# A change to a kernel

A Trainium2 kernel in raw Bass. Each change is traced through the code before it is run; then its result is given, and at the end why.

## The inputs

From the reference program:

~~~python
kernel_name = 'mk_macaron_d1_jaxref_r8_08ded8'
~~~

The reference program's inputs, by name, type and shape:

~~~text
L0_attn_x: float32 [8, 512, 256]
L0_attn_w_q: float32 [256, 2048]
L0_attn_w_kv: float32 [256, 1024]
L0_attn_w_dense: float32 [2048, 256]
L0_ffn_sim_matrix: float32 [256, 16]
L0_ffn_gates: float32 [16]
L0_ffn_q_proj: float32 [16, 256, 128]
L0_ffn_k_proj: float32 [16, 256, 128]
L0_ffn_v_proj: float32 [16, 256, 128]
L0_ffn_o_proj: float32 [16, 128, 256]
~~~

## The kernel

This version passes the check below. Parts that the changes do not touch are left out, as marked.

~~~python
from contextlib import ExitStack
import concourse.bass as bass
from concourse import mybir
ALU = mybir.AluOpType
ACT = mybir.ActivationFunctionType
AX = mybir.AxisListType
F32 = mybir.dt.float32
F32R = mybir.dt.float32r
BF16 = mybir.dt.bfloat16
F16 = mybir.dt.float16
P = 128
B, SEQ, C = 8, 512, 256
CK = C // P
QT = SEQ // P
TILES = B * QT
E, H = 16, 128
HEADS, GROUPS, D = 16, 4, 128
# ... lines 18 to 31 left out
def reach(eng, sem, value):
    if not isinstance(value, int) or value > 0:
        eng.wait_ge(sem, value)
# ... lines 35 to 42 left out
class Constants:
    def __init__(self, nc, ctx, m):
        def sb(n, shape):
            return ctx.enter_context(nc.sbuf_tensor(n, shape, F32))
        def sem(n):
            return ctx.enter_context(nc.semaphore(n))
        self.m = m
        self.sim = sb("sim", [P, CK, E])
        self.sq = sb("sim_sq", [P, CK, E])
        self.norm = sb("sim_norm", [P, E])
        self.rnorm = sb("sim_rnorm", [P, E])
        self.simn = sb("sim_unit", [P, CK, E])
# ... lines 55 to 57 left out
        self.powered, self.unit = sem("sim_powered"), sem("sim_unit_ready")
        self.hi, self.lo = sem("sim_hi_ready"), sem("sim_lo_ready")
# ... lines 60 to 63 left out
    def fill(self, pool, ones):
# ... lines 65 to 67 left out
        pool.memset(m.ident[:], 0.0).then_inc(filled, 1)
        pool.memset(m.ident_bf[:], 0.0).then_inc(filled, 1)
        pool.memset(m.mask[:], 0.0).then_inc(filled, 1)
        pool.iota(m.rank_i[:], pattern=[[-1, E]], base=E, channel_multiplier=0).then_inc(filled, 1)
        pool.wait_ge(filled, 6)
        for ident in (m.ident, m.ident_bf):
            pool.affine_select(out=ident[:], in_=ident[:], compare_op=ALU.not_equal, fill=1.0, base=0,
                               pattern=[[-1, P]], channel_multiplier=1).then_inc(filled, 1)
        pool.affine_select(out=m.mask[:], in_=m.mask[:], compare_op=ALU.is_ge, fill=MASKED, base=0,
# ... lines 77 to 84 left out
    def sums(self, pe, sums, ones):
        pe.wait_ge(self.filled, 1)
        pe.wait_ge(self.squared, 1)
        for k in range(CK):
            last = pe.matmul(sums, ones, self.sq[:, k], start=(k == 0), stop=(k == CK - 1))
# ... lines 90 to 101 left out
    def units(self, dve):
        dve.wait_ge(self.powered, 1)
        for k in range(CK):
            last = dve.tensor_tensor(self.simn[:, k], self.sim[:, k], self.rnorm[:], ALU.mult)
        last.then_inc(self.unit, 1)
    def split_lo(self, dve):
        dve.wait_ge(self.unit, 1)
        dve.wait_ge(self.hi, CK)
        for k in range(CK):
            last = dve.tensor_tensor(self.m.simw[:, k, E:2 * E], self.simn[:, k], as_f32(self.m.simw[:, k, 0:E]),
                                     ALU.subtract)
        last.then_inc(self.lo, 1)
    def gate_exps(self, act):
        act.wait_ge(self.loaded, 32)
        act.activation(self.gate[:], self.gate[:], ACT.Exp, scale=-1.0).then_inc(self.gexp, 1)
    def split_hi(self, act):
        act.wait_ge(self.unit, 1)
        for k in range(CK):
            act.activation(self.m.simw[:, k, 0:E], self.simn[:, k], ACT.Copy).then_inc(self.hi, 1)
# ... lines 121 to 133 left out
def ffn(nc, m, name, const, sim_matrix, gates, q_proj, k_proj, v_proj, o_proj, x_in, out):
    with ExitStack() as ctx:
        def sb(n, shape, dt=F32):
            return ctx.enter_context(nc.sbuf_tensor(f"{name}_{n}", shape, dt))
        def ps(n):
            return ctx.enter_context(nc.psum_tensor(f"{name}_{n}", [P, 512], F32))
        def sem(n):
            return ctx.enter_context(nc.semaphore(f"{name}_{n}"))
        wm = sb("mix_weights", [P, E, 2, CK, QKV], F32R)
        wo = sb("out_weights", [P, OG, 2, 2 * C], F32R)
        stage_mix = nc.alloc_sbuf_tensor_at(f"{name}_mix_stage", [P, STAGE_MIX, CK * QKV], F32,
                                            offset=nc.sbuf_base - 4 * OG * 2 * 2 * C)
        stage_out = sb("out_stage", [P, STAGE_OUT, 2 * C])
# ... lines 147 to 150 left out
        y = sb("y", [P, 2, C])
        y_sq = sb("y_squares", [P, C])
# ... lines 153 to 155 left out
        yT = sb("yT", [P, 2, 2, C], F32R)
# ... lines 157 to 179 left out
        qT = sb("qT", [P, 2, P], F32R)
        kT = sb("kT", [P, QT, 2, P], F32R)
        v = sb("v", [P, QT, 2, H], F32R)
        s_max = sb("score_neg_max", [P, 1])
        s_bias = sb("score_bias", [P, 1])
        prob = sb("prob", [P, SEQ])
        p_sum = sb("prob_sum", [P, 1])
        p_rsum = sb("prob_rsum", [P, 1])
# ... lines 188 to 191 left out
        odd = sb("out_odd", [P, 2, C])
        ring = [ps(f"ring{i}") for i in range(RING)]
        tr = ps("transposes")
        sc = ps("scores")
        pt = ps("probs_av")
# ... lines 197 to 246 left out
        def _(sp):
            def load_x(sp, sem, t0, t1):
                sp.dma_start(m.x[:, t0:t1, :], x_rows[:, t0:t1, :]).then_inc(sem, 16)
            def load_mix(e):
# ... lines 251 to 254 left out
                dst = stage_mix[:, e % STAGE_MIX].rearrange("p (k n) -> p k n", k=CK)
# ... lines 256 to 294 left out
        def _(pe):
            def bank_free(T, i):
                p = i - RING
                if not inside(T, 2):
                    reach(pe, mix_done, E * T + p + 1)
# ... lines 300 to 310 left out
            def transpose_y(T, t):
                pe.wait_ge(y_done, T + 1)
                reach(pe, qk_lo, T - 2)
                if isinstance(T, int) and T == 1:
                    pe.wait_ge(yT_lo, 1)
                for k in range(CK):
                    last = pe.transpose(tr[:, k * P:(k + 1) * P], y[:, t % 2, k * P:(k + 1) * P], m.ident[:])
                last.then_inc(yT_tr, 1)
            def gate_dots(T, t):
                pe.wait_ge(yT_hi, T + 1)
                pe.wait_ge(yT_lo, T + 1)
                if const and isinstance(T, int) and T == 0:
                    pe.wait_ge(const.lo, 1)
                reach(pe, dot_read, T)
                for k in range(CK):
                    for half in range(2):
                        last = pe.matmul(sc[:, 0:2 * E], yT[:, t % 2, half, k * P:(k + 1) * P], m.simw[:, k],
                                         start=(k == 0 and half == 0), stop=(k == CK - 1 and half == 1))
                last.then_inc(dots_ready, 1)
            def mix(T, t, e):
# ... lines 331 to 336 left out
                bank = ring[mix_bank(T, e)]
                n = 0
                for k in range(CK):
                    for h, wh in ((0, 0), (1, 0), (0, 1)):
                        last = pe.matmul(bank[:, 0:QKV], yT[:, t % 2, h, k * P:(k + 1) * P], wm[:, e, wh, k],
                                         start=(n == 0), stop=(n == 3 * CK - 1))
                        n += 1
                last.then_inc(mix_ready, 1)
            def transpose_qk(T, t):
                pe.wait_ge(merged, 2 * T + 1)
                pe.wait_ge(yT_lo, (T + 3) if inside(T + 2, 0) else TILES)
                for i in range(2):
                    last = pe.transpose(tr[:, i * P:(i + 1) * P], qkv[:, i * H:(i + 1) * H], m.ident[:])
                last.then_inc(qk_tr, 1)
            def scores(T, t):
# ... lines 352 to 355 left out
                out_ap = sc[:, 0:n].rearrange("p (j k) -> p j k", k=P)
                for i, (h, kh) in enumerate(((0, 0), (1, 0), (0, 1))):
                    pe.matmul(out_ap, qT[:, h], kT[:, 0:t + 1, kh], start=(i == 0), stop=False)
                pe.matmul(sc[:, t * P:n], m.ident_bf[:], m.mask[:], start=False, stop=True).then_inc(scores_ready, 1)
            def transpose_probs(T, t):
                pe.wait_ge(exp_done, T + 1)
                reach(pe, av_done, T)
                for j in range(t + 1):
                    last = pe.transpose(pt[:, j * P:(j + 1) * P], prob[:, j * P:(j + 1) * P], m.ident[:])
                last.then_inc(pt_tr, 1)
            def attend(T, t):
                pe.wait_ge(pt_hi, T + 1)
                pe.wait_ge(pt_lo, T + 1)
                pe.wait_ge(v_lo, T + 1)
                for j in range(t + 1):
                    for half in range(2):
                        last = pe.matmul(pt[:, 0:2 * P], v[:, j, half], pT[:, j].rearrange("p h q -> p (h q)"),
                                         start=(j == 0 and half == 0), stop=(j == t and half == 1))
                last.then_inc(av_ready, 1)
            def project(T, t, g, bank):
# ... lines 376 to 380 left out
                for i, (h, wh) in enumerate(((0, 0), (1, 0), (0, 1))):
                    last = pe.matmul(bank[:], avT[:, t % 2, h], wo[:, g, wh], start=(i == 0), stop=(i == 2))
                last.then_inc(out_ready, 1)
            def slot(T, t):
                for e in range(E):
# ... lines 386 to 397 left out
                    if e == 6 and inside(T, 1):
                        scores(T - 1, (t + 3) % QT)
                    if e == 9 and inside(T, 1):
                        transpose_probs(T - 1, (t + 3) % QT)
                    if e == 12 and inside(T, 1):
                        attend(T - 1, (t + 3) % QT)
            if const:
                const.sums(pe, sc[:, 0:E], odd[:, 0, 0:P])
# ... lines 406 to 409 left out
        def _(dve):
# ... lines 411 to 416 left out
            def ln_aggregate(T, t):
                dve.wait_ge(stats_done, T + 1)
                reach(dve, var_done, T - 1)
                settle(dve)
                dve.bn_aggr(mv[:, t % 2], stats[:, t % 2]).then_inc(mv_done, 1)
            def ln_apply(T, t):
                dve.wait_ge(rstd_done, T + 1)
                reach(dve, yT_tr, T - 1)
                reach(dve, ss_done, T - 1)
                dve.tensor_scalar(y[:, t % 2], tile_of(m.x, T), mv[:, t % 2, 0:1], rstd[:, t % 2:t % 2 + 1],
                                  ALU.subtract, ALU.mult).then_inc(y_done, 1)
            def split_y(T, t):
                dve.wait_ge(yT_hi, T + 1)
                dve.tensor_tensor(yT[:, t % 2, 1], tr[:, 0:C], as_f32(yT[:, t % 2, 0]), ALU.subtract).then_inc(yT_lo, 1)
            def gate_dot(T, t):
                dve.wait_ge(dots_ready, T + 1)
                dve.tensor_copy(dot[:], sc[:, E:2 * E]).then_inc(logit_done, 1)
                dve.wait_ge(logit_done, 3 * T + 1)
                dve.tensor_tensor(dot[:], sc[:, 0:E], dot[:], ALU.add).then_inc(dot_read, 1)
            def gate_logit(T, t):
                dve.wait_ge(dot_read, T + 1)
                dve.wait_ge(rn_done, T + 1)
                reach(dve, pool_gate, 9 * T)
# ... lines 440 to 453 left out
            def gate_sum(T, t):
                dve.wait_ge(kept_done, T + 1)
                dve.tensor_reduce(g_sum[:], g_kept[:], AX.X, ALU.add).then_inc(logit_done, 1)
# ... lines 457 to 462 left out
            def sum_mix(T, t, e):
                into = acc[:, t % 2, e % 2]
                bank = ring[mix_bank(T, e)]
                if e == 0:
                    dve.wait_ge(w_done, T + 1)
                if e < 2:
                    reach(dve, merged, 2 * T - 2)
# ... lines 470 to 472 left out
                if e < 2:
                    dve.tensor_scalar(into, bank[:, 0:QKV], w[:, t, e:e + 1], None, ALU.mult).then_inc(mix_done, 1)
                else:
                    dve.scalar_tensor_tensor(into, bank[:, 0:QKV], w[:, t, e:e + 1], into,
                                             ALU.mult, ALU.add).then_inc(mix_done, 1)
            def sum_output(T, t, g, bank):
# ... lines 479 to 486 left out
                dve.scalar_tensor_tensor(x, bank[:, 0:C], wt[:, 2 * g:2 * g + 1], x, ALU.mult, ALU.add)
                if g == 0:
                    dve.tensor_scalar(odd[:, t % 2], bank[:, C:2 * C], wt[:, 1:2], None, ALU.mult).then_inc(out_done, 1)
                else:
                    dve.scalar_tensor_tensor(odd[:, t % 2], bank[:, C:2 * C], wt[:, 2 * g + 1:2 * g + 2], odd[:, t % 2],
                                             ALU.mult, ALU.add).then_inc(out_done, 1)
            def split_qk(T, t):
                dve.wait_ge(qk_hi, T + 1)
                dve.tensor_tensor(qT[:, 1], tr[:, 0:P], as_f32(qT[:, 0]), ALU.subtract)
                dve.tensor_tensor(kT[:, t, 1], tr[:, P:2 * P], as_f32(kT[:, t, 0]), ALU.subtract).then_inc(qk_lo, 1)
            def score_max(T, t):
                dve.wait_ge(scores_ready, T + 1)
                dve.tensor_reduce(s_max[:], sc[:, 0:(t + 1) * P], AX.X, ALU.max).then_inc(smax_done, 1)
                dve.wait_ge(smax_done, T + 1)
                dve.tensor_scalar(s_bias[:], s_max[:], -SCALE, None, ALU.mult).then_inc(sbias_done, 1)
            def split_probs(T, t):
                n = (t + 1) * P
                dve.wait_ge(pt_hi, T + 1)
                dve.tensor_tensor(pT[:, 0:t + 1, 1], pt[:, 0:n].rearrange("p (j q) -> p j q", q=P),
                                  as_f32(pT[:, 0:t + 1, 0]), ALU.subtract).then_inc(pt_lo, 1)
            def prob_rsum(T, t):
                dve.wait_ge(exp_done, T + 1)
                dve.reciprocal(p_rsum[:], p_sum[:]).then_inc(p_rsum_done, 1)
# ... lines 510 to 512 left out
            def sum_av(T, t):
                dve.wait_ge(av_ready, T + 1)
                dve.tensor_copy(av_half[:], pt[:, P:2 * P]).then_inc(av_half_done, 1)
                reach(dve, av_lo, T)
                dve.wait_ge(av_half_done, T + 1)
                dve.tensor_tensor(av[:], pt[:, 0:P], av_half[:], ALU.add).then_inc(av_done, 1)
            def split_weights(n):
                if n in ON_POOL:
                    return
                raw, hi, lo = weight_halves(n)
                hi_done(dve, n)
                dve.tensor_tensor(lo, raw, as_f32(hi), ALU.subtract).then_inc(w_lo, 1)
            def slot(T, t):
                nxt, prev, nn = (t + 1) % QT, (t + 3) % QT, (t + 2) % QT
                for e in range(E):
# ... lines 528 to 560 left out
                    if inside(T, 1):
                        if e == 4:
                            split_qk(T - 1, prev)
                        if e == 7:
                            score_max(T - 1, prev)
                        if e == 9:
                            prob_rsum(T - 1, prev)
                        if e == 10:
                            split_probs(T - 1, prev)
                        if e == 11:
                            output_weights(T - 1, prev)
                        if e == 13:
                            sum_av(T - 1, prev)
# ... lines 574 to 577 left out
            if const:
                const.copy_sums(dve, sc[:, 0:E])
# ... lines 580 to 602 left out
        def _(act):
            def y_squares(T, t):
                act.wait_ge(y_done, T + 1)
                reach(act, ss_min_done, T - 1)
                reach(act, ss_done, T)
                act.activation(y_sq[:], y[:, t % 2], ACT.Square, accum_out=y_ss[:, t % 2:t % 2 + 1]).then_inc(ss_done, 1)
            def split_y(T, t):
                act.wait_ge(yT_tr, T + 1)
                act.activation(yT[:, t % 2, 0], tr[:, 0:C], ACT.Copy).then_inc(yT_hi, 1)
            def split_qk(T, t):
                act.wait_ge(qk_tr, T + 1)
                act.activation(qT[:, 0], tr[:, 0:P], ACT.Copy)
                act.activation(kT[:, t, 0], tr[:, P:2 * P], ACT.Copy).then_inc(qk_hi, 1)
            def gate_exp(T, t):
                act.wait_ge(pool_gate, 9 * T + 3)
                reach(act, kept_done, T)
                act.activation(g_exp[:], gated[:], ACT.Exp, bias=neg_max[:, 0:1]).then_inc(g_exp_done, 1)
            def exponentials(T, t):
# ... lines 621 to 623 left out
                reach(act, p_rsum_done, T)
                act.activation(prob[:, 0:n], sc[:, 0:n], ACT.Exp, bias=s_bias[:, 0:1], scale=SCALE,
                               accum_out=p_sum[:, 0:1]).then_inc(exp_done, 1)
            def split_probs(T, t):
                n = (t + 1) * P
                act.wait_ge(pt_tr, T + 1)
                act.activation(pT[:, 0:t + 1, 0], pt[:, 0:n].rearrange("p (j q) -> p j q", q=P), ACT.Copy).then_inc(pt_hi, 1)
            def split_weights(n):
                raw, hi, lo = weight_halves(n)
# ... lines 633 to 636 left out
                act.activation(hi, raw, ACT.Copy).then_inc(w_hi, 1)
            def slot(T, t):
                for e in range(E):
# ... lines 640 to 651 left out
                    if e == 9 and inside(T, 1):
                        split_probs(T - 1, (t + 3) % QT)
# ... lines 654 to 666 left out
        def _(pool):
            def ln_rstd(T, t):
                pool.wait_ge(mv_done, T + 1)
                reach(pool, rstd_done, T)
# ... lines 671 to 673 left out
                reach(pool, y_done, T - 1)
                pool.tensor_tensor(rstd[:, t % 2:t % 2 + 1], var_eps[:], m.power[:, 0:1], ALU.pow).then_inc(rstd_done, 1)
            def y_rnorm(T, t):
                pool.wait_ge(ss_done, T + 1)
                reach(pool, rn_done, T)
# ... lines 679 to 681 left out
                reach(pool, logit_done, 3 * (T - 2) + 2)
                pool.tensor_tensor(y_rn[:, t % 2:t % 2 + 1], y_ss_min[:], m.power[:, 0:1], ALU.pow).then_inc(rn_done, 1)
            def gate_choice(T, t):
                n = 9 * T
                pool.wait_ge(top_done, T + 1)
                reach(pool, g_exp_done, T)
                reach(pool, kept_done, T)
# ... lines 689 to 707 left out
            def merge_qkv(T, t):
                a = acc[:, t % 2]
                pool.wait_ge(mix_done, E * T + E)
                reach(pool, qk_tr, T)
                pool.tensor_tensor(qkv[:, 0:2 * H], a[:, 0, 0:2 * H], a[:, 1, 0:2 * H], ALU.add).then_inc(merged, 1)
                reach(pool, v_lo, T)
# ... lines 714 to 730 left out
            def split_weights(n):
                raw, hi, lo = weight_halves(n)
                hi_done(pool, n)
                pool.tensor_tensor(lo, raw, as_f32(hi), ALU.subtract).then_inc(w_lo_pool, 1)
            def slot(T, t):
                nxt, prev, nn = (t + 1) % QT, (t + 3) % QT, (t + 2) % QT
# ... lines 737 to 739 left out
                if inside(T, 1):
                    merge_qkv(T - 1, prev)
                    split_v(T - 1, prev)
# ... lines 743 to 754 left out
                if inside(T, 1):
                    split_av(T - 1, prev)
# ... lines 757 to 769 left out
HL = 2
K_COLS = GROUPS * D
PT_STEP = 3 * P
PT_COLS = 15 * P
PROB_SCALE = 2.0 ** 15
PROB_AT = (0, P, 3 * P, 6 * P)
PROB_COLS = 10 * P
def load_attention_weights(nc, wq, wk, wv, wd, w_q, w_kv, w_dense):
# ... lines 778 to 781 left out
    per = cols // C
    pieces = [(kv[:, k, 0:K_COLS], wk, k, 0, K_COLS) for k in range(CK)]
    pieces += [(kv[:, k, K_COLS:], wv, k, 0, K_COLS) for k in range(CK)]
    pieces += [(q[:, k, n:n + cols], wq, k, n, cols) for n in range(0, HEADS * D, cols) for k in range(CK)]
    pieces += [(dense[:, h:h + per, :], wd, 0, h * C, cols) for h in range(0, HEADS, per)]
    slots = 8
    with ExitStack() as ctx:
        stage = ctx.enter_context(nc.sbuf_tensor("attn_weight_stage", [P, slots, cols], F32))
        loaded = [ctx.enter_context(nc.semaphore(f"aw_loaded{i}")) for i in range(slots)]
        hi = ctx.enter_context(nc.semaphore("aw_hi"))
        lo = ctx.enter_context(nc.semaphore("aw_lo"))
        block = ctx.enter_context(nc.Block())
        @block.sync
        def _(sp):
            for n, (src, _, _, _, width) in enumerate(pieces):
                reach(sp, lo, n - slots + 1)
                dst = stage[:, n % slots, 0:width]
                if len(src.shape) == 3:
                    dst = dst.rearrange("p (h c) -> p h c", c=C)
                sp.dma_start(dst, src).then_inc(loaded[n % slots], 16)
        @block.scalar
        def _(act):
            for n, (_, dst, k, at, width) in enumerate(pieces):
                act.wait_ge(loaded[n % slots], 16 * (n // slots + 1))
                act.activation(dst[:, 0, k, at:at + width], stage[:, n % slots, 0:width], ACT.Copy).then_inc(hi, 1)
        @block.vector
        def _(dve):
            for n, (_, dst, k, at, width) in enumerate(pieces):
                dve.wait_ge(hi, n + 1)
                dve.tensor_tensor(dst[:, 1, k, at:at + width], stage[:, n % slots, 0:width],
                                  as_f32(dst[:, 0, k, at:at + width]), ALU.subtract).then_inc(lo, 1)
def projections(h):
    if h == 14:
        return {"B": ("q", 15), "C": ("z", 0), "D": ("z", 1), "E": ("z", 2), "F": ("z", 3)}
    if h == 15:
        return {"C": ("q", 0), "E": ("k", 0)}
    extra = {0: {"C": ("v", 0, 0), "D": ("v", 0, 1), "E": ("v", 0, 2)}, 1: {"C": ("v", 0, 3)}, 2: {"E": ("k", 1)},
             3: {"E": ("v", 1, 0)}, 4: {"E": ("v", 1, 1)}, 5: {"E": ("v", 1, 2)}, 6: {"E": ("v", 1, 3)},
             7: {"E": ("k", 2)}, 11: {"E": ("k", 3)}}
    return {"B": ("q", h + 1)} | extra.get(h, {})
PROLOGUE = [("z", 0), ("z", 1), ("z", 2), ("z", 3), ("q", 0), ("k", 0)]
NEXT_ITEM = [("z", 0), ("z", 1), ("z", 2), ("z", 3), ("q", 0), ("k", 0)]
USES = [(h, place, what) for h in range(HEADS) for place, what in sorted(projections(h).items())]
ITEM_USES = len(USES)
def use_index(b, h, place):
    n = [i for i, (uh, up, _) in enumerate(USES) if (uh, up) == (h, place)][0]
    return len(PROLOGUE) + ITEM_USES * b + n
def use_of(b, what):
    if what in NEXT_ITEM:
        return len(PROLOGUE) + ITEM_USES * (b - 1) + [w for _, _, w in USES].index(what) if not (
            isinstance(b, int) and b == 0) else PROLOGUE.index(what)
    return len(PROLOGUE) + ITEM_USES * b + [w for _, _, w in USES].index(what)
def attention_slots(slot):
    def run(eng):
        for b in range(B):
            for h in range(HEADS):
                slot(b, h)
        slot(B, 0)
        slot(B, 1)
    return run
def turn_of(i):
    return QT - 1 - i
def unit(b, h, lag):
    item, head = (b, h - lag) if h >= lag else (b - 1, h - lag + HEADS)
    number = item * HEADS + head
    if isinstance(b, int) and not 0 <= number < B * HEADS:
        return None
    return item, head, number
def attention(nc, m, w_q, w_kv, w_dense, out):
    with ExitStack() as ctx:
        def sb(n, shape, dt=F32):
            return ctx.enter_context(nc.sbuf_tensor(f"attn_{n}", shape, dt))
        def ps(n):
            return ctx.enter_context(nc.psum_tensor(f"attn_{n}", [P, 512], F32))
        def sem(n):
            return ctx.enter_context(nc.semaphore(f"attn_{n}"))
        wq = sb("wq", [P, HL, CK, HEADS * D], F32R)
        wk = sb("wk", [P, HL, CK, K_COLS], F32R)
        wv = sb("wv", [P, HL, CK, K_COLS], F32R)
        wd = sb("wd", [P, HL, 1, HEADS * C], F32R)
        load_attention_weights(nc, wq, wk, wv, wd, w_q, w_kv, w_dense)
        stats = sb("ln_stats", [P, QT, 6])
        mv = sb("ln_mean_var", [P, QT, 2])
        var_eps = sb("ln_var_eps", [P, QT])
        rstd = sb("ln_rstd", [P, QT])
        z = sb("z", [P, QT, C])
        zT = sb("zT", [P, HL, CK, SEQ], F32R)
        kT = sb("kT", [P, GROUPS, HL, SEQ], F32R)
        v = sb("v", [P, QT, HL, K_COLS], F32R)
        qT = sb("qT", [P, 2, HL, SEQ], F32R)
        s_bias = sb("score_neg_max", [P, 2, QT])
        p_sum = sb("prob_sum", [P, 2, QT])
        p_rsum = sb("prob_rsum", [P, 2, QT])
        expo = sb("exponentials", [P, PROB_COLS])
        p_factor = sb("prob_factor", [P, 2, QT])
        prob = sb("probs", [P, HL * PROB_COLS], F16)
# ... lines 878 to 885 stand in the diff
        zeroed = sem("zeroed")
        pj_ready, pj_hi, pj_lo = sem("pj_ready"), sem("pj_hi"), sem("pj_lo")
        s_ready, s_max, e_done, r_done = sem("s_ready"), sem("s_max"), sem("exp"), sem("rsum")
        p_hi, p_lo = sem("prob_hi"), sem("prob_lo")
        t_landed, t_cast = [sem(f"turned{i}") for i in range(QT)], sem("probsT")
        c_ready, c_hi, c_lo = sem("c_ready"), sem("c_hi"), sem("c_lo")
        d_ready, x_added = sem("d_ready"), sem("x_added")
# ... lines 893 to 910 stand in the diff
        def prob_half(half, i):
            return prob_halves(i).rearrange("p (j h k) -> p j h k", h=HL, k=P)[:, :, half]
        def landed(i):
            return turned[:].rearrange("p j h q -> p (j h) q")[:, 0:HL * (i + 1), i * P:(i + 1) * P]
        def cast(i):
# ... lines 916 to 921 stand in the diff
            return not (isinstance(b, int) and (b == B or (b == B - 1 and h >= 14 and what in NEXT_ITEM)))
        @block.sync
        def _(sp):
            for n in range(B * HEADS):
                for i in reversed(range(QT)):
                    sp.wait_ge(p_lo, done_of(n, i))
                    reach(sp, t_cast, done_of(n - 1, i))
                    sp.dma_start_transpose(landed(i), prob_halves(i)).then_inc(t_landed[i], 16)
            if out is not None:
                out_rows = out.rearrange("b (t p) c -> b p t c", p=P)
                with sp.Fori(0, B) as b:
                    sp.wait_ge(x_added, b * 2 + 2)
                    sp.dma_start(out_rows[bass.ds(b, 1)].rearrange("a p t c -> p (a t) c"),
                                 m.x[:, bass.ds(b * QT, QT), :]).then_inc(stored, 16)
                sp.wait_ge(stored, 16 * B)
        @block.tensor
        def _(pe):
            def product(out_ap, stationary, moving, first, last):
                for n, (a, c) in enumerate(((0, 0), (1, 0), (0, 1))):
                    mm = pe.matmul(out_ap, stationary(a), moving(c), start=first and n == 0, stop=last and n == 2,
# ... lines 942 to 961 stand in the diff
                b, h, n = u
# ... lines 963 to 973 stand in the diff
                pe.wait_ge(t_cast, QT * n + QT)
                if h == 0:
                    pe.wait_ge(pj_lo, use_of(b, ("v", 0, QT - 1)) + 1)
                if h == HEADS // 2:
                    pe.wait_ge(pj_lo, use_of(b, ("v", 1, QT - 1)) + 1)
                if n == 0:
                    pe.wait_ge(zeroed, HL)
                reach(pe, c_lo, n)
                g = h // PER
                for j in range(QT):
                    q0 = min(j, 2)
                    at = j * PT_STEP + q0 * P
                    mm = product(cx[:, q0 * P:SEQ], lambda a: v[:, j, a, g * D:(g + 1) * D],
                                 lambda c: pT[:, c, at:at + SEQ - q0 * P], j == 0, j == QT - 1)
                mm.then_inc(c_ready, 1)
            def dense(u, half):
                b, h, n = u
                if half == 0:
                    pe.wait_ge(c_lo, n + 1)
                if h == 0:
                    reach(pe, x_added, 2 * b - 1 + half)
                for t in (2 * half, 2 * half + 1):
                    mm = product(dn[half][:, (t % 2) * C:(t % 2 + 1) * C], lambda a: cT[:, h % 2, a, t * P:(t + 1) * P],
                                 lambda c: wd[:, c, 0, h * C:(h + 1) * C], h == 0 and t % 2 == 0, h == HEADS - 1)
# ... lines 998 to 1008 stand in the diff
                place("B")
                if now:
                    scores(now, 1)
                    scores(now, 0)
                place("C")
                if prev2:
                    dense(prev2, 0)
                place("D")
# ... lines 1017 to 1024 stand in the diff
            attention_slots(slot)(pe)
        @block.vector
        def _(dve):
            def layer_norm(b, t):
                T = b * QT + t
                dve.bn_stats(stats[:, t], tile_of(m.x, T)).then_inc(stats_done, 1)
                dve.wait_ge(stats_done, T + 1)
                reach(dve, var_done, T - QT + 1)
                settle(dve)
                dve.bn_aggr(mv[:, t], stats[:, t]).then_inc(mv_done, 1)
            def layer_norm_apply(b, t):
                T = b * QT + t
                dve.wait_ge(rstd_done, T + 1)
                if not (isinstance(b, int) and b == 0):
                    dve.wait_ge(pj_ready, use_of(b - 1, ("z", t)) + 1)
# ... lines 1040 to 1046 stand in the diff
                else:
                    dve.tensor_tensor(lo, raw, as_f32(hi), ALU.subtract).then_inc(pj_lo, 1)
# ... lines 1049 to 1061 stand in the diff
                dve.tensor_scalar(p_factor[:, h % 2, half], p_rsum[:, h % 2, half], PROB_SCALE, None,
                                  ALU.mult).then_inc(r_done, 1)
            def split_probs(u, i):
                _, h, n = u
                dve.wait_ge(p_hi, done_of(n, i))
                at, width = PROB_AT[i], (i + 1) * P
                dve.scalar_tensor_tensor(prob_half(1, i), expo[:, at:at + width].rearrange("p (j k) -> p j k", k=P),
                                         p_factor[:, h % 2, i:i + 1], prob_half(0, i),
                                         ALU.mult, ALU.subtract).then_inc(p_lo, 1)
            def split_context(u):
                _, h, n = u
                dve.wait_ge(c_hi, n + 1)
                dve.scalar_tensor_tensor(cT[:, h % 2, 1], cx[:], 1.0 / PROB_SCALE, as_f32(cT[:, h % 2, 0]),
                                         ALU.mult, ALU.subtract).then_inc(c_lo, 1)
            def add_to_x(b):
                for half in range(2):
                    dve.wait_ge(d_ready, 2 * b + half + 1)
                    x = m.x[:, bass.ds(b * QT + 2 * half, 2), :].rearrange("p t c -> p (t c)") if not isinstance(b, int) \
                        else m.x[:, b * QT + 2 * half:b * QT + 2 * half + 2, :].rearrange("p t c -> p (t c)")
                    dve.tensor_tensor(x, x, dn[half][:], ALU.add).then_inc(x_added, 1)
            def slot(b, h):
                now, prev, prev2 = unit(b, h, 0), unit(b, h, 1), unit(b, h, 2)
                def place(p):
# ... lines 1085 to 1112 stand in the diff
                        layer_norm(b + 1, h - 8)
                    if 9 <= h < 13:
                        layer_norm_apply(b + 1, h - 9)
                place("F")
                if h == 1 and prev2:
                    add_to_x(b - 1)
            for t in range(QT):
                layer_norm(0, t)
            for t in range(QT):
                layer_norm_apply(0, t)
            for n, what in enumerate(PROLOGUE):
                split(n, what)
            attention_slots(slot)(dve)
# ... lines 1126 to 1132 stand in the diff
                _, h, n = u
# ... lines 1134 to 1140 stand in the diff
                act.wait_ge(r_done, 4 * n + 4 - i // 2 * 2)
                reach(act, t_landed[i], 16 * n)
                at, width = PROB_AT[i], (i + 1) * P
                act.activation(prob_half(0, i), expo[:, at:at + width].rearrange("p (j k) -> p j k", k=P), ACT.Copy,
                               scale=p_factor[:, h % 2, i:i + 1]).then_inc(p_hi, 1)
            def split_context(u):
                _, h, n = u
                act.wait_ge(c_ready, n + 1)
                act.activation(cT[:, h % 2, 0], cx[:], ACT.Copy, scale=1.0 / PROB_SCALE).then_inc(c_hi, 1)
            def slot(b, h):
                now, prev, prev2 = unit(b, h, 0), unit(b, h, 1), unit(b, h, 2)
                def place(p):
# ... lines 1153 to 1175 stand in the diff
                split(n, what)
            attention_slots(slot)(act)
        @block.gpsimd
        def _(pool):
            def ln_rstd(b, t):
                T = b * QT + t
                pool.wait_ge(mv_done, T + 1)
                reach(pool, rstd_done, T - QT + 1)
                settle(pool)
                pool.tensor_scalar(var_eps[:, t:t + 1], mv[:, t, 1:2], LN_EPS, None, ALU.add).then_inc(var_done, 1)
                pool.wait_ge(var_done, T + 1)
                reach(pool, z_done, T - QT + 1)
                pool.tensor_tensor(rstd[:, t:t + 1], var_eps[:, t:t + 1], m.power[:, 0:1], ALU.pow).then_inc(rstd_done, 1)
            def cast_turned(u, i):
                b, h, n = u
                pool.wait_ge(t_landed[i], 16 * (n + 1))
                reach(pool, c_ready, n)
                pool.tensor_copy(cast(i), turned[:, 0:i + 1, :, i * P:(i + 1) * P]).then_inc(t_cast, 1)
            def slot(b, h):
                prev = unit(b, h, 1)
                if prev:
                    for i in reversed(range(QT)):
                        cast_turned(prev, i)
                if 8 <= h < 12 and not (isinstance(b, int) and b >= B - 1):
                    ln_rstd(b + 1, h - 8)
            for half in range(HL):
                at = 3 * PT_STEP + 2 * P
                pool.memset(as_f32(pT[:, half, at:at + P]), 0.0).then_inc(zeroed, 1)
            for t in range(QT):
                ln_rstd(0, t)
            attention_slots(slot)(pool)
def program(nc, inputs, out, parts=("ffn1", "attn", "ffn2")):
    x_in, w_q, w_kv, w_dense, sim_matrix, gates, q_proj, k_proj, v_proj, o_proj = inputs
    with ExitStack() as ctx:
        def sb(n, shape, dt=F32):
            return ctx.enter_context(nc.sbuf_tensor(n, shape, dt))
        m = Resident()
        m.x = sb("x", [P, TILES, C])
        m.ident = sb("ident", [P, P])
        m.ident_bf = sb("ident_bf", [P, P], BF16)
        m.mask = sb("causal_mask", [P, P], BF16)
        m.power = sb("power", [P, E])
        m.rank_i = sb("rank_i", [P, E], mybir.dt.int32)
        m.rank = sb("rank", [P, E])
        m.sig = sb("sigmoid_gates", [P, E])
        m.simw = sb("sim_weights", [P, CK, 2 * E], F32R)
        m.mix_loaded = [ctx.enter_context(nc.semaphore(f"mix_loaded{i}")) for i in range(MIX_IN_FLIGHT)]
        m.out_loaded = [ctx.enter_context(nc.semaphore(f"out_loaded{i}")) for i in range(OUT_IN_FLIGHT)]
        m.w_hi, m.w_lo, m.w_lo_pool = [ctx.enter_context(nc.semaphore(n)) for n in ("w_hi", "w_lo", "w_lo_pool")]
        const = Constants(nc, ctx, m)
        ffn(nc, m, "ffn1", const, sim_matrix, gates, q_proj, k_proj, v_proj, o_proj, x_in, None if len(parts) > 1 else out)
        if "attn" in parts:
            attention(nc, m, w_q, w_kv, w_dense, None if "ffn2" in parts else out)
        if "ffn2" in parts:
            ffn(nc, m, "ffn2", None, None, None, q_proj, k_proj, v_proj, o_proj, None, out)
_INS = ["L0_attn_x", "L0_attn_w_q", "L0_attn_w_kv", "L0_attn_w_dense", "L0_ffn_sim_matrix", "L0_ffn_gates",
        "L0_ffn_q_proj", "L0_ffn_k_proj", "L0_ffn_v_proj", "L0_ffn_o_proj"]
def kernel(**inputs):
    import numpy as _np
    import concourse.bacc as _bacc
    from concourse import mybir as _mybir
    from concourse.bass_utils import run_bass_kernel_spmd as _run
    nc = _bacc.Bacc("TRN2", target_bir_lowering=False, num_devices=1)
    arrays, args = {}, []
    for name in _INS:
        a = _np.ascontiguousarray(inputs[name])
        arrays[f"in_{name}_dram"] = a
        args.append(nc.dram_tensor(f"in_{name}_dram", a.shape, _mybir.dt.from_np(a.dtype), kind="ExternalInput").ap())
    out = nc.dram_tensor("out_0_dram", (B, SEQ, C), F32, kind="ExternalOutput").ap()
    program(nc, args, out)
    r = _run(nc, [arrays], core_ids=[0])
    return r.results[0]["out_0_dram"]
~~~

## The check

Each version is built for the chip and then run in the instruction-level simulator with its race detector on. The run must end, and the outputs must be finite and agree with the reference within bounds. A version can fail by a data race, a semaphore race, a deadlock, NaN or inf, wrong values, a read of memory that it has not written, or a refusal by the build. The simulator fills memory that was never written with NaN and refuses most reads of bytes that still belong to an earlier tile.

## Change 1, to the kernel above

~~~diff
--- before.py
+++ after.py
@@ -878,8 +878,8 @@
         turned = sb("turned", [P, QT, HL, SEQ], F16)
         pT = sb("probsT", [P, HL, PT_COLS], F32R)
         cT = sb("ctxT", [P, 2, HL, SEQ], F32R)
-        pj = ps("projections")
-        sc = [ps(f"scores{i}") for i in range(QT)]
+        pj = [ps(f"projections{i}") for i in range(2)]
+        sc = [ps(f"scores{i}") for i in range(QT - 1)]
         cx = ps("ctx")
         dn = [ps("dense0"), ps("dense1")]
         stats_done, mv_done, var_done, rstd_done, z_done = sem("stats"), sem("mv"), sem("var_eps"), sem("rstd"), sem("z")
@@ -893,18 +893,19 @@
         if out is not None:
             stored = sem("stored")
         block = ctx.enter_context(nc.Block())
-        def use_halves(what):
+        def use_halves(n, what):
+            bank = pj[n % 2]
             if what[0] == "z":
                 t = what[1]
-                return (pj[:, 0:C].rearrange("p (k n) -> p k n", k=CK), zT[:, 0, :, t * P:(t + 1) * P],
+                return (bank[:, 0:C].rearrange("p (k n) -> p k n", k=CK), zT[:, 0, :, t * P:(t + 1) * P],
                         zT[:, 1, :, t * P:(t + 1) * P])
             if what[0] == "q":
-                return pj[:], qT[:, what[1] % 2, 0], qT[:, what[1] % 2, 1]
+                return bank[:], qT[:, what[1] % 2, 0], qT[:, what[1] % 2, 1]
             if what[0] == "k":
-                return pj[:], kT[:, what[1], 0], kT[:, what[1], 1]
+                return bank[:], kT[:, what[1], 0], kT[:, what[1], 1]
             pair, j = what[1:]
             at = slice(pair * 2 * D, (pair + 1) * 2 * D)
-            return pj[:, 0:2 * D], v[:, j, 0, at], v[:, j, 1, at]
+            return bank[:, 0:2 * D], v[:, j, 0, at], v[:, j, 1, at]
         def prob_halves(i):
             at = HL * PROB_AT[i]
             return prob[:, at:at + HL * (i + 1) * P]
@@ -916,6 +917,8 @@
             if i == 0:
                 return pT[:, :, 0:P].rearrange("p h (j q) -> p j h q", q=P)
             return pT[:, :, i * P:i * P + (i + 1) * PT_STEP].rearrange("p h (j q) -> p j h q", q=PT_STEP)[:, :, :, 0:P]
+        def scores_bank(i):
+            return sc[turn_of(i) % (QT - 1)]
         def done_of(n, i):
             return QT * n + turn_of(i) + 1
         def has_projection(b, h, what):
@@ -942,20 +945,21 @@
                                    skip_group_check=True)
                 return mm
             def project(b, n, what):
-                reach(pe, pj_lo, n)
+                reach(pe, pj_lo, n - 1)
+                bank = pj[n % 2]
                 if what[0] == "z":
                     t = what[1]
                     pe.wait_ge(z_done, b * QT + t + 1)
                     for k in range(CK):
-                        mm = pe.transpose(pj[:, k * P:(k + 1) * P], z[:, t, k * P:(k + 1) * P], m.ident[:])
+                        mm = pe.transpose(bank[:, k * P:(k + 1) * P], z[:, t, k * P:(k + 1) * P], m.ident[:])
                 elif what[0] in "qk":
                     w, col = (wq, what[1] * D) if what[0] == "q" else (wk, what[1] * D)
                     for k in range(CK):
-                        mm = product(pj[:], lambda a: w[:, a, k, col:col + D], lambda c: zT[:, c, k], k == 0, k == CK - 1)
+                        mm = product(bank[:], lambda a: w[:, a, k, col:col + D], lambda c: zT[:, c, k], k == 0, k == CK - 1)
                 else:
                     pair, j = what[1:]
                     for k in range(CK):
-                        mm = product(pj[:, 0:2 * D], lambda a: zT[:, a, k, j * P:(j + 1) * P],
+                        mm = product(bank[:, 0:2 * D], lambda a: zT[:, a, k, j * P:(j + 1) * P],
                                      lambda c: wv[:, c, k, pair * 2 * D:(pair + 1) * 2 * D], k == 0, k == CK - 1)
                 mm.then_inc(pj_ready, 1)
             def scores(u, i):
@@ -963,11 +967,11 @@
                 if i == QT - 1:
                     pe.wait_ge(pj_lo, use_of(b, ("q", h)) + 1)
                     pe.wait_ge(pj_lo, use_of(b, ("k", h // PER)) + 1)
-                reach(pe, e_done, done_of(n - 1, i))
+                reach(pe, e_done, done_of(n, QT - 1) if i == 0 else done_of(n - 1, 0 if i == QT - 1 else i))
                 width = max(i + 1, 2) * P
-                product(sc[i][:, 0:width], lambda a: qT[:, h % 2, a, i * P:(i + 1) * P],
+                product(scores_bank(i)[:, 0:width], lambda a: qT[:, h % 2, a, i * P:(i + 1) * P],
                         lambda c: kT[:, h // PER, c, 0:width], True, False)
-                pe.matmul(sc[i][:, i * P:(i + 1) * P], m.ident_bf[:], m.mask[:], start=False, stop=True,
+                pe.matmul(scores_bank(i)[:, i * P:(i + 1) * P], m.ident_bf[:], m.mask[:], start=False, stop=True,
                           skip_group_check=True).then_inc(s_ready, 1)
             def attend(u):
                 b, h, n = u
@@ -998,11 +1002,13 @@
                 if h == HEADS - 1:
                     mm.then_inc(d_ready, 1)
             def slot(b, h):
-                now, prev, prev2 = unit(b, h, 0), unit(b, h, 1), unit(b, h, 2)
+                now, prev2 = unit(b, h, 0), unit(b, h, 2)
                 def place(p):
                     what = projections(h).get(p)
                     if what and has_projection(b, h, what):
                         project(b + 1 if h >= 14 and what in NEXT_ITEM else b, use_index(b, h, p), what)
+                if prev2:
+                    attend(prev2)
                 if now:
                     scores(now, 3)
                     scores(now, 2)
@@ -1017,8 +1023,6 @@
                 if prev2:
                     dense(prev2, 1)
                 place("E")
-                if prev:
-                    attend(prev)
                 place("F")
             for n, what in enumerate(PROLOGUE):
                 project(0, n, what)
@@ -1040,7 +1044,7 @@
                 dve.tensor_scalar(z[:, t], tile_of(m.x, T), mv[:, t, 0:1], rstd[:, t:t + 1],
                                   ALU.subtract, ALU.mult).then_inc(z_done, 1)
             def split(n, what):
-                raw, hi, lo = use_halves(what)
+                raw, hi, lo = use_halves(n, what)
                 dve.wait_ge(pj_hi, n + 1)
                 if what[0] == "q":
                     dve.scalar_tensor_tensor(lo, raw, SCALE, as_f32(hi), ALU.mult, ALU.subtract).then_inc(pj_lo, 1)
@@ -1049,13 +1053,11 @@
             def score_max(u, i):
                 _, h, n = u
                 dve.wait_ge(s_ready, QT * n + turn_of(i) + 1)
-                dve.tensor_reduce(s_bias[:, h % 2, i:i + 1], sc[i][:, 0:(i + 1) * P], AX.X, ALU.max,
+                dve.tensor_reduce(s_bias[:, h % 2, i:i + 1], scores_bank(i)[:, 0:(i + 1) * P], AX.X, ALU.max,
                                   negate=True).then_inc(s_max, 1)
             def prob_rsum(u, i):
                 _, h, n = u
                 dve.wait_ge(e_done, done_of(n, i))
-                if i % 2:
-                    return
                 half = slice(i, i + 2)
                 dve.reciprocal(p_rsum[:, h % 2, half], p_sum[:, h % 2, half]).then_inc(r_done, 1)
                 dve.wait_ge(r_done, 4 * n + 3 - i)
@@ -1085,28 +1087,23 @@
                     what = projections(h).get(p)
                     if what and has_projection(b, h, what):
                         split(use_index(b, h, p), what)
+                if prev:
+                    prob_rsum(prev, 0)
+                    for i in reversed(range(QT)):
+                        split_probs(prev, i)
                 if now:
                     score_max(now, 3)
                 if prev2:
                     split_context(prev2)
                 if now:
                     score_max(now, 2)
+                    score_max(now, 1)
+                    score_max(now, 0)
                 place("B")
                 if now:
-                    score_max(now, 1)
-                    prob_rsum(now, 3)
                     prob_rsum(now, 2)
-                    score_max(now, 0)
-                    split_probs(now, 3)
                 place("C")
-                if now:
-                    split_probs(now, 2)
-                    prob_rsum(now, 1)
-                    prob_rsum(now, 0)
                 place("D")
-                if now:
-                    split_probs(now, 1)
-                    split_probs(now, 0)
                 place("E")
                 if not (isinstance(b, int) and b >= B - 1):
                     if 8 <= h < 12:
@@ -1126,7 +1123,7 @@
         @block.scalar
         def _(act):
             def split(n, what):
-                raw, hi, _ = use_halves(what)
+                raw, hi, _ = use_halves(n, what)
                 act.wait_ge(pj_ready, n + 1)
                 act.activation(hi, raw, ACT.Copy, scale=SCALE if what[0] == "q" else 1.0).then_inc(pj_hi, 1)
             def exponential(u, i):
@@ -1134,7 +1131,7 @@
                 act.wait_ge(s_max, done_of(n, i))
                 reach(act, p_lo, done_of(n - 1, i))
                 at, width = PROB_AT[i], (i + 1) * P
-                act.activation(expo[:, at:at + width], sc[i][:, 0:width], ACT.Exp, bias=s_bias[:, h % 2, i:i + 1],
+                act.activation(expo[:, at:at + width], scores_bank(i)[:, 0:width], ACT.Exp, bias=s_bias[:, h % 2, i:i + 1],
                                accum_out=p_sum[:, h % 2, i:i + 1]).then_inc(e_done, 1)
             def split_probs(u, i):
                 _, h, n = u
@@ -1153,23 +1150,21 @@
                     what = projections(h).get(p)
                     if what and has_projection(b, h, what):
                         split(use_index(b, h, p), what)
+                if prev:
+                    for i in reversed(range(QT)):
+                        split_probs(prev, i)
                 if prev2:
                     split_context(prev2)
                 if now:
                     exponential(now, 3)
+                    exponential(now, 2)
                 place("B")
                 if now:
-                    exponential(now, 2)
                     exponential(now, 1)
-                    split_probs(now, 3)
-                    exponential(now, 0)
-                    split_probs(now, 2)
                 place("C")
                 if now:
-                    split_probs(now, 1)
+                    exponential(now, 0)
                 place("D")
-                if now:
-                    split_probs(now, 0)
                 place("E")
                 place("F")
             for n, what in enumerate(PROLOGUE):
~~~

### Trace

1. Hunks in order.
- Allocation: `pj` becomes two banks, `sc` three. `cx` and `dn` are unchanged.
- `use_halves(n, what)` picks `pj[n % 2]`. Destinations in `zT`, `qT`, `kT`, `v` are unchanged.
- New `scores_bank(i)` = `sc[turn_of(i) % 3]`.
- `project`: wait on `pj_lo` drops from n to n - 1, with outputs in `bank`.
- `scores`: new `e_done` thresholds.
- PE `slot`: `attend(prev)` at the end becomes `attend(prev2)` at the start.
- DVE `split`, `score_max` and `prob_rsum` get bank names. The odd-`i` early return goes.
- DVE and ACT `slot`: `split_probs` and `prob_rsum(.., 0)` move to the next slot as `prev`; exponentials and maxima are reordered.

2. PSUM space. Before: 1 + 4 + 1 + 2 = 8 banks. After: 2 + 3 + 1 + 2 = 8 banks. The Trainium skill gives 8 banks per partition, so this fits. SBUF does not change.

3. Score banks. `turn_of` maps 3, 2, 1, 0 to 0, 1, 2, 3, so the banks are 0, 1, 2, 0. Turns i = 3 and i = 0 share bank 0. `scores(n, 0)` waits for `e_done` >= `done_of(n, 3)` = 4n + 1. That exponential itself waited for `s_max` of the same turn, so both readers are finished. `scores(n, 3)` waits for `done_of(n - 1, 0)` = 4n, the last reader of bank 0. Turns 2 and 1 wait for 4n - 2 and 4n - 1, the right values for their own banks. Closed.

4. Could the shared bank deadlock? In slot n, PE does scores 3, 2, B, 1, 0. ACT does exponential 3 before its place B and needs only `s_max` 4n + 1. DVE issues that max before it waits for scores 0. PE place B needs only older `pj_lo` counts. ACT does exponential 1 after B, and DVE does maxima 1 and 0 before B. PE needs no B split before scores 0. The chain moves.

5. Probabilities. `prob_rsum(now, 2)` waits for `e_done` 4n + 2 and gives `r_done` 4n + 1, then 4n + 2. In the next slot `prob_rsum(prev, 0)` waits for 4n + 4 and gives 4n + 3 and 4n + 4. ACT `split_probs` wants 4n + 2 for i = 3, 2 and 4n + 4 for i = 1, 0. The counts match. The removed `prob_rsum(now, 3)` was only a wait for 4n + 1, which 4n + 2 covers. `expo` is guarded by `reach(act, p_lo, done_of(n - 1, i))`. `p_sum`, `s_bias` and `p_factor` have two parities, and the next writer of a parity comes two units later, after the readers' `p_hi` and `e_done` waits.

6. Turned tiles and attend. In slot s, `attend` of unit s - 2 waits for `t_cast` 4(s - 2) + 4. The pool casts that unit in its slot s - 1, fed by `p_lo` from DVE slot s - 1. Its `reach(pe, c_lo, n)` needs contexts through s - 3, also from slot s - 1. `pT` is rewritten only after `reach(pool, c_ready, n)`. `dense(prev2, 0)` waits for `c_lo` n + 1 from `split_context(prev2)` in the same slot. No cycle appears. For `v`, pair 1 is rewritten from slot h = 3, while attend of head 15 of the previous item runs at h = 1. Pair 0 is rewritten from h = 0, and its last reader, head 7, ran at slot 9. Closed.

7. Bank reuse in `project`. Use n writes `pj[n % 2]`, last used by n - 2. `reach(pe, pj_lo, n - 1)` means splits 0 to n - 2 are done, and the lo split itself followed `pj_hi`. The bank is protected.

8. Was `reach(pe, pj_lo, n)` guarding anything besides the bank? The q, k and v uses read `zT`, whose bytes are written by the splits of the z uses. ACT writes hi, `act.activation(hi, raw, ACT.Copy, ...)`, and DVE writes lo, `dve.tensor_tensor(lo, raw, as_f32(hi), ALU.subtract)`. The old wait made every earlier split complete before any projection read `zT`. The question is what orders the last z split now.

9. Prologue trip: `PROLOGUE` is z0, z1, z2, z3, q0, k0 with n = 0 to 5, issued back to back.
- n = 2 waits for `pj_lo` >= 1, and n = 3 waits for `pj_lo` >= 2, plus `z_done` 4.
- n = 4 is q0. It waits for `pj_lo` >= 3, meaning z0, z1 and z2 are split.
- Its moving operand is `zT[:, c, k]`, all 512 columns, for c = 0 and c = 1.
- Columns 384 to 511 are written by split n = 3: ACT after `pj_ready` >= 4 with `pj_hi` reaching 4, then DVE after `pj_hi` >= 4 with `pj_lo` reaching 4.

PE waits for neither `pj_hi` 4 nor `pj_lo` 4 before q0. The q branch has no other wait, and nothing stands between the two `project` calls in `for n, what in enumerate(PROLOGUE)`. Both the hi write and the lo write of z3's columns are unordered with q0's reads.

10. Does queue order help? The writers are ACT and DVE and the reader is PE. The Trainium skill states that the engines are independent processors synchronized only through semaphores. The only possible help is the threshold 3, satisfied by z2's lo increment, and DVE runs the z3 subtraction after that. So at the moment the wait passes the z3 lo bytes are not written, and the lo product (third pair, `(0, 1)`) may read them before or during the write. This does not close.

11. The k0 use, n = 5, waits for `pj_lo` >= 4, which covers z3. Only q0 is exposed in the prologue.

12. Steady state: z3 sits at h = 14 place F and q0 at h = 15 place C. In between, `scores(now, 0)` waits for `e_done` 4n + 1, reached through `s_max` of slot 15. DVE issues that max after the z3 split, and ACT issues the exponential after its hi split. This relies on their in-order queues, which the skill calls strict FIFO. That trip has a chain; the prologue has none.

13. Weighing. The sharing of bank 0, the counts and the one-slot shift all close. The fault is the missing order between z3's split and q0's matmuls in the prologue. It is met at the first attention projections and is present on every schedule as an unordered write and read of `zT`. Depending on timing, the same read could instead surface as unwritten or stale bytes, or as wrong scores. The race detector should report the unordered pair first.

Verdict before the run: it fails with a data race (chance of passing: 4 in 100).

### Result

The version failed with a data race.

~~~text
RaceCondition: Single-core race (core 0)
READ(attn_zT) without proper synchronization with prior op WRITE(attn_zT) which is Activation instruction #267, but this READ is only synchronized with Activation instructions through #266.
Prior Instruction I-26390 : ACT Activation wait:S[attn_pj_ready]>=4 out=[dt.float32r@attn_zT_set+384:[[2048, 128], [512, 2], [1, 128]]] in=[dt.float32@attn_projections1_set:[[512, 128], [1, 256]], 0, 1, 0] func=ActivationFunctionType.Copy  update:S[attn_pj_hi]++1
Current Instruction I-14281 :  PE Matmult wait:S[attn_pj_lo]>=3 out=[dt.float32@attn_projections0_set:[[512, 128], [1, 512]]] in=[dt.float32r@attn_zT_set:[[2048, 128], [1, 512]], dt.float32r@attn_wq_set:[[8192, 128], [1, 128]]] start_tensor_calc=True stop_tensor_calc=False tile_size=(128, 128) tile_position=(0, 0) 
~~~

## Trying a fix

Step 9 found it: instruction I-14281 is q0 waiting for `attn_pj_lo` >= 3, while Activation #267, I-26390, writes z3's `zT` columns from 384 behind `attn_pj_ready` >= 4. The `reach(pe, pj_lo, n - 1)` line dropped that order; a `zT` reader must name z3's split.

~~~diff
--- before.py
+++ after.py
@@ -954,4 +954,5 @@
                         mm = pe.transpose(bank[:, k * P:(k + 1) * P], z[:, t, k * P:(k + 1) * P], m.ident[:])
                 elif what[0] in "qk":
+                    pe.wait_ge(pj_lo, use_of(b, ("z", QT - 1)) + 1)
                     w, col = (wq, what[1] * D) if what[0] == "q" else (wk, what[1] * D)
                     for k in range(CK):
~~~

In the prologue q0 now waits for `pj_lo` >= 4; that subtraction waited for `pj_hi` >= 4, so both halves are ordered. At h = 15 the wait names place F of h = 14, already issued, so no cycle appears. The v uses follow q0 on PE. Bank protection and both banks stay. The remaining risk is a second fault in the shifted probability or context chain, whose counts close on a recount. Chance of passing: 88 in 100.

The patched version passed the check.

The pass confirms that the added wait cures the fault in the simulator; the patched version was not run on a chip. Only the overlap of q0 with z3's split is given up, and both banks stay. For k0 and later uses the wait adds nothing new. "a `zT` reader must name z3's split" is too strong: the v uses name none and follow q0 on PE. By the chain of step 12, a wait before q0 in the `PROLOGUE` loop alone should also do; no run tested that.

## Why change 1 failed

The deciding rule is the one cited in step 10: engines are independent and ordered only through semaphores. Before the change `reach(pe, pj_lo, n)` gave q0 a wait for 4 as a by-product of guarding the single bank. The DVE lo write is unordered in the same way, though the message does not name it. A chip is exposed too: q0 may be computed from unfinished `zT` columns.

The trace in hindsight. Steps 8 and 9 decided it: they found the second duty of the old wait and the z3 to q0 pair, with the threshold that the run printed.

Step 1 is false in "`prob_rsum` get bank names": that function touches no bank and only loses its `if i % 2` return. Step 10 is false in "at the moment the wait passes the z3 lo bytes are not written": the wait is >= 3, so it may also pass at 4; only the guarantee is missing. Step 4 is false in "needs only `s_max` 4n + 1": exponential 3 also waits for `p_lo` through `reach(act, p_lo, done_of(n - 1, i))`. The splits of the previous unit, issued earlier in the same slot on ACT and DVE, supply it, so the chain still moves. Step 5 gives the wrong reason for `p_sum`: its writer is ACT, and the `p_hi` and `e_done` waits it names are on DVE. ACT's own `r_done` waits in `split_probs` put the reciprocal that reads a parity before the exponentials that rewrite it two units later, so the conclusion stands. Step 10 also stresses the lo read, while the message names the hi write, which step 9 covers.

The steady-state chain of step 12 recounts correctly, but no run tested it alone: the failing version stopped at the prologue's race, and the patched version has the explicit wait at h = 15 as well. The pass of the patched version, which keeps the three score banks and the shifted `attend`, supports steps 3 to 7 in the simulator.

To carry over. When a second buffer lets a reuse wait drop by one, list every other tensor that the old threshold ordered, here `zT`, and recount the wait for the first consumer issued right after its last producer.
